# A change to a kernel

A Trainium2 kernel in raw Bass. Each change is traced through the code before it is run; then its result is given, and at the end why.

## The inputs

From the reference program:

~~~python
kernel_name = 'mk_gnn_resnorm_d4_gnn_r32_e7ddc2'
~~~

The reference program's inputs, by name, type and shape:

~~~text
x: float32 [3125, 96]
src: int32 [50000]
dst: int32 [50000]
edge_attr_32: float32 [50000, 32]
edge_weight: float32 [50000]
L1_gnn_W0: float32 [2, 96, 96]
L1_gnn_b0: float32 [2, 96]
L1_gnn_W1: float32 [2, 96, 96]
L1_gnn_b1: float32 [2, 96]
L1_gnn_W2: float32 [2, 192, 96]
L1_gnn_b2: float32 [2, 96]
L3_gnn_W1_msg: float32 [96, 96]
L3_gnn_W1_edge: float32 [32, 96]
L3_gnn_W1_root: float32 [96, 96]
L3_gnn_b1: float32 [96]
L3_gnn_W2_msg: float32 [96, 96]
L3_gnn_W2_edge: float32 [32, 96]
L3_gnn_W2_root: float32 [96, 96]
L3_gnn_b2: float32 [96]
~~~

## The kernel

This version passes the check below. Parts that the changes do not touch are left out, as marked.

~~~python
from contextlib import ExitStack, contextmanager
import concourse.bass as bass
from concourse import mybir
F32 = mybir.dt.float32
F16 = mybir.dt.float16
BF16 = mybir.dt.bfloat16
I32 = mybir.dt.int32
ALU = mybir.AluOpType
ACT = mybir.ActivationFunctionType
AX = mybir.AxisListType
RMAX = bass.bass_isa.ReduceOp.max
P = 128
# ... lines 13 to 19 stand in the diff
MORE = -(-T // 8) * 8
SLOTS = NW + MORE
SG = -(-SLOTS // P)
FG = NW // P
KEYS = NB * W
SPLIT = (0, 131, 261, T)
PARTS = len(SPLIT) - 1
MB = NB + PARTS
STEPS, ALPHA = 16, 0.1
GROUP = 4
# ... lines 30 to 42 stand in the diff
ECN = 2 * STEPS
# ... lines 44 to 51 stand in the diff
def stage(nc, tag):
    used = []
    def sem(name):
        used.append(nc.alloc_semaphore(f"{name}_{tag}"))
        return used[-1]
    with ExitStack() as c:
        yield c, sem
    nc.clear_and_free_semaphores(used)
    nc.all_engine_barrier()
class Names:
# ... lines 62 to 64 left out
        self.eng, self.sem, self.n = eng, sem, 0
# ... lines 66 to 69 left out
def carver(at):
    flat, at_byte = at.rearrange("p i n -> p (i n)"), [0]
    def take(name, shape, dtype):
        count = 1
        for n in shape[1:]:
            count *= n
        size = 2 if dtype == F16 else 4
        start = at_byte[0] // 2
        at_byte[0] += -(-count * size // 64) * 64
        assert at_byte[0] <= 2 * flat.shape[1]
        part = flat[0:shape[0], start:start + count * size // 2]
        part = part if dtype == F16 else part.bitcast(dtype)
        return part.rearrange("p (a b) -> p a b", b=shape[2]) if len(shape) == 3 else part
    return take
def bc_mid(ap, n):
    return ap.unsqueeze(1).to_broadcast([ap.shape[0], n, ap.shape[1]])
def blocks_of(ap):
    return ap.rearrange("p (i f) -> p i f", f=D)
# ... lines 88 to 123 left out
def prepare(nc, m, d):
    with stage(nc, "prepare") as (c, sem):
        sb = carver(m.at[:])
        dsti, srci = sb("dsti", [P, T], I32), sb("srci", [P, T], I32)
# ... lines 128 to 147 left out
        spread, srcs, headr = sem("places_spread"), sem("sources_loaded"), sem("heads_read")
        ahead, unset = sem("streams_before_loaded"), sem("first_stream_set")
# ... lines 150 to 162 left out
        slots, rows, offs = sem("slot_rows"), sem("slot_edges"), sem("offsets_stored")
# ... lines 164 to 166 left out
        def _(sp):
            sp.dma_start(dsti[:], d.dst_s).then_inc(edges, 16)
            sp.dma_start(srci[:], d.src_s).then_inc(srcs, 16)
            sp.dma_start(m.w[:], d.w_s).then_inc(srcs, 16)
            sp.wait_ge(unset, 1)
            sp.dma_start(prevs[1:P, 0:1], d.dst_s[0:P - 1, T - 1:T], allow_slow_non_contiguous=True).then_inc(ahead, 16)
# ... lines 173 to 177 left out
            sp.dma_start(srow[:], d.ptr.rearrange("(a n) -> a n", a=1).to_broadcast([P, 16 * NB])).then_inc(read, 16)
# ... lines 179 to 187 left out
        def _(g):
# ... lines 189 to 192 left out
            for k in range(SG):
                nc.gpsimd.indirect_dma_start(dg[:, k, :], None, d.dst_rows,
                                             bass.IndirectOffsetOnAxis(ti[:, k:k + 1], 0)).then_inc(rows, 16)
                nc.gpsimd.indirect_dma_start(sg[:, k, :], None, d.src_rows,
                                             bass.IndirectOffsetOnAxis(ti[:, k:k + 1], 0)).then_inc(rows, 16)
            g.wait_ge(rows, 32 * SG)
        @b.vector
        def _(v):
# ... lines 201 to 228 left out
            v.sem_inc(lowr, 1)
# ... lines 230 to 318 left out
        def _(a):
# ... lines 320 to 327 left out
        def _(pe):
            pe.wait_ge(consts, 1)
            nc.tensor.matmul(m.ps[:, 0, 0:NB], zero16[:], zero16[:, 0:NB], start=True, stop=False,
                             skip_group_check=True).then_inc(zeroed, 1)
            pe.wait_ge(zeroed, 1)
            pe.sem_inc(free, 2)
            for k in range(T // TURN):
                for h, (a, n) in enumerate(((0, HALF[0]), (HALF[0], HALF[1]))):
                    pe.wait_ge(lows, 2 * k + h + 1)
                    for j in range(a, a + n):
                        mm = nc.tensor.matmul(m.ps[:, 0, 0:NB], onelo[:, j, :],
# ... lines 339 to 347 left out
            for k in range(SG):
                nc.tensor.transpose(m.ps[:, 4 + k // 4, (k % 4) * P:(k % 4 + 1) * P], rel[:, k, :], m.ident[:])
                mm = nc.tensor.transpose(m.ps[:, 6 + k // 4, (k % 4) * P:(k % 4 + 1) * P], lof[:, k, :], m.ident[:])
            mm.then_inc(turned, 1)
def build_counts(nc, m, d):
    with stage(nc, "build") as (c, sem):
        sb = lambda n, s, t: c.enter_context(nc.sbuf_tensor(n, s, t))
# ... lines 355 to 361 left out
        onehot, product = sem("onehots"), sem("slot_products")
        copied, added = sem("pairs_copied"), sem("slots_added")
# ... lines 364 to 390 left out
            def onehots(s):
                if s >= RING:
                    v.wait_ge(product, s - RING + 1)
                nc.vector.tensor_scalar(onekey[:, s % RING, :], m.row16[:, 0:KEYS], m.keyT[:, s:s + 1], None,
                                        ALU.is_equal)
                nc.vector.tensor_scalar(oneplace[:, s % RING, :], m.row16[:, 0:P], m.lowT[:, s:s + 1], None,
                                        ALU.is_equal).then_inc(onehot, 1)
# ... lines 398 to 422 left out
def count_product(nc, m, parts, blk, bank, before=None):
# ... lines 424 to 426 left out
        mm = nc.tensor.matmul(m.ps[:, bank, 0:2 * D], m.at[:, s, blk * P:(blk + 1) * P], parts[:, s, :],
                              start=(s == 0), stop=(s == NB - 1))
# ... lines 429 to 431 left out
        sb = lambda n, s, t: c.enter_context(nc.sbuf_tensor(n, s, t))
        parts = sb("parts", [P, 2, NB, 2 * D], F16)
# ... lines 434 to 439 left out
        un, scl = sb("un0", [P, 1], F32), sb("scl0", [P, 1], F32)
        chain, mx, amx, ready = sem("l0_chain"), sem("g_max"), sem("g_max_all"), sem("g_parts")
        prod, taken, high = sem("l0_products"), sem("l0_product_taken"), sem("high_part")
# ... lines 443 to 543 left out
def sage(nc, m, d, layer):
    with stage(nc, f"l1_{layer}") as (c, sem):
        sb = lambda n, s, t: c.enter_context(nc.sbuf_tensor(n + f"_{layer}", s, t))
# ... lines 547 to 551 left out
        parts = sb("nbparts", [P, NB, 2 * D], F16)
# ... lines 553 to 556 left out
        un, scl = sb("un1", [P, 1], F32), sb("scl1", [P, 1], F32)
        wl, chain = sem("sage_weights"), sem("sage_chain")
        turned, xcp, nbd, hsd = sem("x_turned"), sem("xT_copied"), sem("nb_product"), sem("hs_product")
        nbc, hsc, outd, outc = sem("nb_copied"), sem("hs_copied"), sem("self_out"), sem("self_out_taken")
        mx, amx, ready = sem("nb_max"), sem("nb_max_all"), sem("nb_parts")
        prod, aggc, aggt, aggtc = sem("agg_product"), sem("agg_copied"), sem("agg_turned"), sem("aggT_copied")
        outb, outbc, half = sem("agg_out"), sem("agg_out_taken"), sem("agg_half")
# ... lines 564 to 576 left out
        def _(g):
# ... lines 578 to 580 left out
        def _(a):
            for g in range(NG + 1):
# ... lines 583 to 588 left out
                if g >= 1:
# ... lines 590 to 595 left out
                    nc.scalar.activation(hsT[:, q % 2, 0:n], m.ps[0:D, 4 + q % 2, 0:n], ACT.Identity,
                                         bias=b1[:]).then_inc(hsc, 1)
# ... lines 598 to 606 left out
        def _(v):
# ... lines 608 to 660 left out
        def _(pe):
            for g in range(NG + 2):
# ... lines 663 to 669 left out
                if 1 <= g <= NG:
# ... lines 671 to 679 left out
                    for j in range(n):
                        mm = nc.tensor.matmul(m.ps[:, 2 + q % 2, j * D:(j + 1) * D], xT[:, q % 2, j * P:(j + 1) * P],
                                              w0[:], start=True, stop=True)
                    mm.then_inc(nbd, 1)
                if g >= 2:
# ... lines 685 to 688 left out
                    for j in range(n):
                        mm = nc.tensor.matmul(m.ps[:, 6 + q % 2, j * D:(j + 1) * D], hsT[:, q % 2, j * P:(j + 1) * P],
# ... lines 691 to 693 left out
            for i in range(NB + 2):
                if i < NB:
                    if i >= 4:
                        pe.wait_ge(aggc, i - 3)
                    count_product(nc, m, parts, i, i % 4).then_inc(prod, 1)
                if 1 <= i <= NB:
# ... lines 700 to 703 left out
                    nc.tensor.transpose(m.ps[0:D, 4 + q % 2, 0:P], agg[:, q % 2, :], m.ident[:]).then_inc(aggt, 1)
# ... lines 705 to 711 left out
def weighted_sum(nc, m, d):
    with stage(nc, "l2") as (c, sem):
        sb = lambda n, s, t: c.enter_context(nc.sbuf_tensor(n, s, t))
        R, CW = 6, 512
# ... lines 716 to 726 left out
        eld, wl = sem("edges_loaded3"), sem("conv_weights")
        srcti, srctf = sb("srcti", [P, T], I32), sb("srctf", [P, T], F32)
        srct = sb("srct", [P, T], F16)
# ... lines 730 to 733 left out
        used, farg = sem("weights_used"), sem("carried_x_gathered")
        whole, wided, wided_v = sem("sums_done"), sem("sums_copied"), sem("sums_copied_v")
# ... lines 736 to 738 left out
        def _(sp):
            rows = d.mt.rearrange("(k p a) -> p k a", p=P, a=NP)
            sp.dma_start(d.xt.rearrange("(i p) f -> p i f", p=P), m.x[:]).then_inc(xst, 16)
            for k in range(MB):
                if k >= R:
                    sp.wait_ge(used, k - R + 1)
                sp.dma_start(mt[:, k % R, :], rows[:, k, :]).then_inc(fetched[k % R], 16)
# ... lines 746 to 748 left out
                if k == R + 1:
                    sp.wait_ge(stm, 1)
                    sp.dma_start(d.srct.rearrange("(p c) -> p c", p=P), srct[:]).then_inc(sts, 16)
# ... lines 752 to 754 left out
        def _(g):
            g.wait_ge(xst, 16)
            for q in range(PARTS):
                nc.gpsimd.indirect_dma_start(far[:, q, :], None, d.xt,
                                             bass.IndirectOffsetOnAxis(m.carried[:, q:q + 1], 0)).then_inc(farg, 16)
            g.wait_ge(farg, 16 * PARTS)
        @b.vector
        def _(v):
# ... lines 763 to 793 left out
            nc.vector.tensor_scalar(srct[:], srctf[:], -float(MID), None, ALU.add).then_inc(stm, 1)
# ... lines 795 to 799 left out
            v.wait_ge(whole, 1)
# ... lines 801 to 810 left out
        def _(a):
            a.dma_start(m.srci[:], d.src_s).then_inc(wl, 16)
            for k in range(2):
                a.dma_start(m.wmr[:, k, 0:D], d.Wmsg[k]).then_inc(wl, 16)
                a.dma_start(m.wmr[:, k, D:2 * D], d.Wroot[k]).then_inc(wl, 16)
                for l in range(LIMBS):
                    a.dma_start(m.we[l * DE:(l + 1) * DE, k, :], d.Wedge[k]).then_inc(wl, 16)
                a.dma_start(m.bias[:, k, :], d.bias[k].rearrange("(a f) -> a f", a=1).to_broadcast([P, D])).then_inc(wl, 16)
            a.wait_ge(whole, 1)
            for q, n in CUTS[0::2]:
                nc.scalar.activation(wide[:, q:q + n], m.ps[0:D, q // CW, 0:n], ACT.Copy).then_inc(wided, 1)
            a.wait_ge(wl, 144 + 32 * (LIMBS - 1))
            square_root(nc, a, m, 6, m.st2[:])
        @b.tensor
        def _(pe):
            for k in range(MB):
                pe.wait_ge(fetched[k % R], 16 * (k // R) + 16)
                if k == NB:
                    pe.wait_ge(farg, 16 * PARTS)
                    pe.wait_ge(rep, 1)
                    nc.tensor.matmul(m.ps[0:D, 7, 0:P], mrep[:], m.ident[:], start=True, stop=True).then_inc(rowd, 1)
                rows = m.x[:, k, :] if k < NB else far[:, k - NB, :]
                for a, n in CUTS:
                    mm = nc.tensor.matmul(m.ps[0:D, a // CW, 0:n], rows, mt[:, k % R, a:a + n], start=(k == 0),
                                          stop=(k == MB - 1))
                mm.then_inc(used, 1)
            pe.wait_ge(used, MB)
            pe.sem_inc(whole, 1)
# ... lines 839 to 848 left out
class TableSems:
    def __init__(self, sem):
        self.turned, self.xcp = sem("x_turned"), sem("xT_copied")
        self.yd, self.yc = sem("y_product"), sem("y_copied")
def table_products(nc, pe, m, q, x, w, base, ready=None):
    for g in range(NG + 1):
        if g < NG:
            a, n = GROUPS[g]
# ... lines 857 to 860 left out
            for j in range(n):
                tr = nc.tensor.transpose(m.ps[0:D, 5 + g % 2, j * P:(j + 1) * P], x[:, a + j, :], m.ident[:])
            tr.then_inc(q.turned, 1)
        if g >= 1:
            p, (a, n) = g - 1, GROUPS[g - 1]
            pe.wait_ge(q.xcp, base + p + 1)
            if p >= 2:
                pe.wait_ge(q.yc, base + p - 1)
            for j in range(n):
                mm = nc.tensor.matmul(m.ps[:, p % 2, j * D:(j + 1) * D], m.xT[:, (a + j) * P:(a + j + 1) * P], w,
                                      start=True, stop=True)
            mm.then_inc(q.yd, 1)
def table_turned(nc, a_, m, q, base):
    for g, (a, n) in enumerate(GROUPS):
        a_.wait_ge(q.turned, base + g + 1)
        nc.scalar.activation(m.xT[:, a * P:(a + n) * P], m.ps[0:D, 5 + g % 2, 0:n * P], ACT.Copy).then_inc(q.xcp, 1)
def table_copy(nc, v, m, q, base, g):
    a, n = GROUPS[g]
    v.wait_ge(q.yd, base + g + 1)
    nc.vector.tensor_reduce(m.ymax[:, g:g + 1], m.ps[:, g % 2, 0:n * D], AX.X, ALU.max, apply_absolute_value=True)
    nc.vector.tensor_copy(m.ytab[:, a:a + n, :], blocks_of(m.ps[:, g % 2, 0:n * D])).then_inc(q.yc, 1)
# ... lines 882 to 969 stand in the diff
                sp.dma_start(out.rearrange("(i p) f -> p i f", p=P), m.x[:]).then_inc(ost, 16)
                sp.wait_ge(ost, 16)
        @b.gpsimd
        def _(g):
# ... lines 974 to 988 stand in the diff
            for r in rgd:
# ... lines 990 to 1058 stand in the diff
                    table_copy(nc, v, m, q, 0, g)
                v.wait_ge(q.yc, NG)
            do(nc.vector.tensor_reduce(gm[:], m.ymax[:], AX.X, ALU.max))
# ... lines 1062 to 1131 stand in the diff
            nc.vector.tensor_tensor_scan(carT[:, 1:P], m.mrow[:, 0:P - 1], lastT[:, 0:P - 1], -BIG,
# ... lines 1133 to 1146 stand in the diff
                do(nc.vector.tensor_tensor(rg[:, blk, :], rg[:, blk, :], cg[:, blk, :], ALU.max))
                do(nc.vector.tensor_tensor(rg[:, blk, :], rg[:, blk, :], bc_last(some[:, blk], D), ALU.mult))
                do(nc.vector.tensor_tensor(rg[:, blk, :], rg[:, blk, :], root[:, blk, :], ALU.add))
                do(nc.vector.scalar_tensor_tensor(m.y[:, blk, :], rg[:, blk, :], 0.01, rg[:, blk, :], ALU.mult,
                                                  ALU.max))
                if layer == 0:
                    v.sem_inc(ydone, 1)
                    while sum(GROUPS[copied]) <= g * ENDS:
                        table_copy(nc, v, m, q, NG, copied)
                        copied += 1
                if layer == 1:
                    do(nc.vector.tensor_tensor(m.y[:, blk, :], m.y[:, blk, :], m.x[:, blk, :], ALU.add))
                    centre(nc, do, m, m.y, rg, blk)
            if layer == 0:
                for g in range(copied, NG):
                    table_copy(nc, v, m, q, NG, g)
                v.wait_ge(q.yc, 2 * NG)
            if layer == 1:
                scale_by_deviation(nc, v, do, m, m.x, m.y, 7)
                v.sem_inc(res, 1)
        @b.tensor
# ... lines 1168 to 1173 stand in the diff
                for j in range(n):
# ... lines 1175 to 1239 stand in the diff
                    i = g * ENDS + j
                    mm = nc.tensor.matmul(m.ps[:, g, j * D:(j + 1) * D], m.sel[:, i * P:(i + 1) * P], carr[:],
                                          start=True, stop=True)
                mm.then_inc(cgd, 1)
            if layer == 0:
                table_products(nc, pe, m, q, m.y, m.wmr[:, 1, 0:D], NG,
                               lambda i: pe.wait_ge(ydone, i // ENDS + 1))
def program(nc, x, src_s, dst_s, w_s, src_rows, dst_rows, eaT, src_t, W0, b0, W1, b1, W2, b2,
            Wm1, We1, Wr1, c1, Wm2, We2, Wr2, c2, out):
# ... lines 1249 to 1253 left out
    d.Wmsg, d.Wedge, d.Wroot, d.bias = [Wm1, Wm2], [We1, We2], [Wr1, Wr2], [c1, c2]
    d.ptr, d.off = dram("ptr", [16 * NB], F32), dram("off", [SG * P], I32)
    d.mt = dram("weight_matrix", [MB * P * NP], F32)
    d.xt, d.yt = dram("x_table", [NP, D], F32), dram("y_table", [NP, D], F32)
    d.eas = dram("edge_limbs", [LIMBS, DE, T, P], BF16)
    d.run, d.srct = dram("run_max", [EP, D], F32), dram("sources_by_tile", [EP], F16)
    with ExitStack() as c:
        sb = lambda n, s, t: c.enter_context(nc.sbuf_tensor(n, s, t))
        m = Names()
        m.ps = c.enter_context(nc.psum_tensor("ps", [P, 8, 512], F32))
        m.x = sb("x_sb", [P, NB, D], F32)
        m.row, m.row16, m.col = sb("row", [P, 256], F32), sb("row16", [P, 256], F16), sb("col", [P, 1], F32)
        m.ident, m.ident16 = sb("ident", [P, P], F32), sb("ident16", [P, P], F16)
        m.upper, m.neglow16 = sb("upper", [P, P], F32), sb("neglow16", [P, P], F16)
        m.ones, m.ones16 = sb("ones", [P, P], F32), sb("ones16", [P, P], F16)
# ... lines 1269 to 1274 left out
        m.before, m.carried = sb("before", [P, PARTS], F32), sb("carried", [P, PARTS], I32)
        with ExitStack() as with_at:
            m.at = with_at.enter_context(nc.sbuf_tensor("at", [P, NB, NP], F16))
# ... lines 1278 to 1290 left out
        m.srci = sb("srci_sb", [P, T], I32)
        m.brk = sb("brk", [P, T], F32)
        m.mrow = sb("mrow", [D, P], F32)
        m.endi, m.streami = sb("endi", [P, NB], I32), sb("streami", [P, NB], I32)
        m.sel = sb("stream_selector", [P, NP], F32)
        m.xT, m.ytab = sb("xT_sb", [D, NP], F32), sb("ytab", [P, NB, D], F32)
        m.wmr, m.we = sb("w_msg_root", [D, 2, 2 * D], F32), sb("w_edge", [LIMBS * DE, 2, D], F32)
        m.bias = sb("conv_bias", [P, 2, D], F32)
        m.last_stream = sb("last_stream", [P, NB], F32)
        m.nocarry, m.some = sb("nocarry", [P, NB], F32), sb("some", [P, NB], F32)
        m.shift, m.unshift = sb("shift", [P, NB], F32), sb("unshift", [P, NB], F32)
# ... lines 1302 to 1305 left out
def kernel(x, src, dst, edge_attr_32, edge_weight, L1_gnn_W0, L1_gnn_b0, L1_gnn_W1, L1_gnn_b1, L1_gnn_W2,
# ... lines 1307 to 1311 left out
    def padded(a, rows, value=0):
# ... lines 1313 to 1317 left out
    ea = padded(edge_attr_32, EP).reshape(P, T, DE)
# ... lines 1319 to 1330 left out
    for name, a in arrays.items():
        a = np.ascontiguousarray(a)
        feeds["in_" + name] = a
        args.append(nc.dram_tensor("in_" + name, a.shape, mybir.dt.from_np(a.dtype), kind="ExternalInput").ap())
    args.append(nc.dram_tensor("out", (NP, D), F32, kind="ExternalOutput").ap())
    program(nc, *args)
    got = run_bass_kernel_spmd(nc, [feeds], core_ids=[0])
    return got.results[0]["out"][:N]
~~~

## The check

Each version is built for the chip and then run in the instruction-level simulator with its race detector on. The run must end, and the outputs must be finite and agree with the reference within bounds. A version can fail by a data race, a semaphore race, a deadlock, NaN or inf, wrong values, a read of memory that it has not written, or a refusal by the build. The simulator fills memory that was never written with NaN and refuses most reads of bytes that still belong to an earlier tile.

## Change 1, to the kernel above

~~~diff
--- before.py
+++ after.py
@@ -13,7 +13,8 @@
 N, D, E, DE = 3125, 96, 50000, 32
 NB = -(-N // P)
 NP = NB * P
-T = -(-E // P)
+TURN = 28
+T = -(-E // (P * TURN)) * TURN
 EP = T * P
 W = 8
 NW = -(-N // (2 * W)) * 2
@@ -30,13 +31,16 @@
 GROUPS = [(a, min(GROUP, NB - a)) for a in range(0, NB, GROUP)]
 NG = len(GROUPS)
 ENDS = 5
-HALF = (9, 8)
-TURN = sum(HALF)
-assert T % TURN == 0
+HALF = (TURN // 2, TURN // 2)
 TN = T // TURN
-PICKED = (0, 3, 6, 9, 12)
-NPK = len(PICKED)
-PK = NPK * P
+PICKS = 8
+PBANKS = PICKS // 2
+EBANKS = 8 - PBANKS
+PK = PICKS * P
+EGROUPS = [(a, min(5, TURN - a)) for a in range(PICKS, TURN, 5)]
+NEG = len(EGROUPS)
+ESTART = {a: e for e, (a, n) in enumerate(EGROUPS)}
+STORES = ((0, EGROUPS[2][0]), (EGROUPS[2][0], TURN - EGROUPS[2][0]))
 MID = 1600
 BY_ACT = (1, 5, 8, 12, 15, 19, 22)
 LIMBS = 3
@@ -44,8 +48,6 @@
 EC = DE * EP // P // ECN
 BY_DVE = tuple(b for b in range(NB) if b not in BY_ACT)
 SPLIT_B = 13
-REST = tuple(j for j in range(TURN) if j not in PICKED)
-NR = len(REST)
 EPS = 1e-5
 BIG = 1.0e30
 @contextmanager
@@ -882,88 +884,60 @@
 def edge_conv(nc, m, d, layer, out):
     with stage(nc, f"conv_{layer}") as (c, sem):
         sb = lambda n, s, t: c.enter_context(nc.sbuf_tensor(n + f"_c{layer}", s, t))
-        root = sb("root", [P, NB, D], F32)
-        ea = sb("ea", [LIMBS * DE, TURN, P], BF16)
+        root, scaledy = sb("root", [P, NB, D], F32), sb("y_scaled", [P, NB, D], F32)
+        ea = sb("ea", [LIMBS * DE, 2, TURN, P], BF16)
         wl, wrest = sb("w_limbs", [LIMBS * DE, LIMBS, D], BF16), sb("w_rest", [LIMBS * DE, D], F32)
-        rows, pairs = sb("rows", [P, TURN, D], F32), sb("picked_pairs", [P, NPK, 2, D], F32)
-        eap = sb("ea_picked", [LIMBS * DE, NPK, P], BF16)
-        run = sb("run", [P, TURN, D], F32)
-        whole = sb("whole_messages", [P, 4, D], F32)
-        slot = [j % 3 for j in range(TURN - 1)] + [3]
+        msg, pairs = sb("messages", [P, 2, TURN, D], F32), sb("picked_pairs", [P, PICKS, 2, D], F32)
         carT, carr, lastT = sb("carT", [D, P], F32), sb("carr", [P, D], F32), sb("lastT", [D, P], F32)
-        rg, cg = sb("rg", [P, NB, D], F32), sb("cg", [P, NB, D], F32)
         parts = sb("yparts", [P, NB, 2 * D], F16)
         hot = sb("source_onehots", [P, NB, PK], F16)
-        srcb, gap = sb("sources_spread", [P, 2, NPK, P], F16), sb("source_gaps", [P, PK], F16)
+        after = carver(hot[:])
+        rg, cg, qrep = after("rg", [P, NB, D], F32), after("cg", [P, NB, D], F32), after("stream_rep", [P, NB, P], F32)
+        srcb, gap = sb("sources_spread", [P, 2, PICKS, P], F16), sb("source_gaps", [P, PK], F16)
         gm, ga, wm = sb("gmc", [P, 1], F32), sb("gac", [P, 1], F32), sb("wmax", [LIMBS * DE, 1], F32)
         un, scl = sb("unc", [P, 1], F32), sb("sclc", [P, 1], F32)
         some = sb("some_unscaled", [P, NB], F32)
         q, chain, ydone = TableSems(sem), sem("conv_chain"), sem("ends_done")
-        mx, amx, scaled = sem("y_max"), sem("y_max_all"), sem("y_scaled")
-        split, wscaled = sem("y_parts"), sem("edge_weights_scaled")
+        mx, amx, scales, scaled = sem("y_max"), sem("y_max_all"), sem("scale_known"), sem("y_scaled")
+        highs, split, wscaled = sem("y_high_parts"), sem("y_parts"), sem("edge_weights_scaled")
         yst, eal = sem("y_stored"), [sem("ea_a"), sem("ea_b")]
-        got = {j: sem(f"row_{j}_gathered") for j in range(TURN) if j not in PICKED}
+        got = [[sem(f"rows_{side}_{g}_gathered") for g in range(NEG)] for side in "ab"]
         srcl = [sem("sources_a_loaded"), sem("sources_b_loaded")]
         hotv, hota, gapd = sem("onehots_by_vector"), sem("onehots_by_scalar"), sem("gaps")
         used, closed, picked = sem("onehots_used"), sem("picked_terms_added"), sem("rows_picked")
-        eapl = sem("ea_picked_loaded")
-        runz = sem("run_cleared")
-        msg, ran, rst = sem("edge_terms"), sem("running_max"), [sem("run_a"), sem("run_b")]
-        summed = sem("messages_summed")
+        paired, seeded = sem("pairs_added"), sem("first_maximum_set")
+        terms, added, ran = sem("edge_terms"), sem("edge_terms_added"), sem("running_max")
+        rst = [[sem(f"run_{side}_{h}_stored") for h in range(2)] for side in "ab"]
         lt, sc, ct, cc = sem("last_turned"), sem("carries"), sem("carry_turned"), sem("carry_copied")
         rgd = [sem(f"ends_gathered_{g}") for g in range(NB // ENDS)]
         cgd, res, ost = sem("carries_selected"), sem("result"), sem("out_stored")
         rd, rc = sem("root_product"), sem("root_copied")
-        if layer == 0:
-            qrep = sb("stream_rep", [P, NB, P], F32)
-            spread, ends, seld = sem("streams_spread"), sem("streams_in_rows"), sem("selector_made")
+        spread, ends, seld = sem("streams_spread"), sem("streams_in_rows"), sem("selector_made")
         b = c.enter_context(nc.Block())
-        spans = ((0, HALF[0]), (HALF[0], HALF[1]))
-        EB = 3
+        by_vector, by_scalar = len(BY_DVE), len(BY_ACT)
         @b.sync
         def _(sp):
             rdram = d.run.rearrange("(p t) f -> p t f", t=T)
             limbs = d.eas.rearrange("l q t e -> (l q) t e")
-            def load_picked_ea(k):
-                of = limbs[:, bass.ds(k * TURN, 3 * NPK), :].rearrange("q (i s) e -> q i s e", s=3)[:, :, 0, :]
-                sp.dma_start(eap[:], of).then_inc(eapl, 16)
-            def load_ea(k, h):
-                a, n = spans[h]
-                sp.dma_start(ea[:, a:a + n, :], limbs[:, bass.ds(k * TURN + a, n), :]).then_inc(eal[h], 16)
+            def load_ea(k):
+                sp.dma_start(ea[:, k % 2, :, :], limbs[:, k * TURN:(k + 1) * TURN, :]).then_inc(eal[k % 2], 16)
             def store_run(k, h):
-                a, n = spans[h]
-                sp.dma_start(rdram[:, bass.ds(k * TURN + a, n), :], run[:, a:a + n, :]).then_inc(rst[h], 16)
-            load_picked_ea(0)
-            for h in range(2):
-                load_ea(0, h)
-            sp.wait_ge(runz, 1)
-            for h in range(2):
-                store_run(0, h)
+                a, n = STORES[h]
+                sp.dma_start(rdram[:, k * TURN + a:k * TURN + a + n, :], msg[:, k % 2, a:a + n, :]).then_inc(rst[k % 2][h], 16)
+            load_ea(0)
+            load_ea(1)
             sp.wait_ge(scaled, 1)
-            sp.dma_start(d.yt.rearrange("(i p) f -> p i f", p=P), m.ytab[:]).then_inc(yst, 16)
-            sp.wait_ge(closed, NPK)
-            load_picked_ea(1)
-            def turn(k, more, ahead):
-                if more:
-                    sp.wait_ge(msg, NR * k + NR // 2)
-                    load_ea(k + 1, 0)
-                sp.wait_ge(ran, TURN * k + (TURN + spans[1][0]))
+            sp.dma_start(d.yt.rearrange("(i p) f -> p i f", p=P), scaledy[:]).then_inc(yst, 16)
+            for k in range(TN):
+                sp.wait_ge(ran, TURN * k + STORES[1][0] + 1)
                 store_run(k, 0)
-                if more:
-                    sp.wait_ge(msg, NR * k + NR)
-                    load_ea(k + 1, 1)
-                if ahead:
-                    sp.wait_ge(closed, NPK * k + 2 * NPK)
-                    load_picked_ea(k + 2)
-                sp.wait_ge(ran, TURN * k + 2 * TURN)
+                if k + 2 < TN:
+                    sp.wait_ge(terms, NEG * k + NEG)
+                    load_ea(k + 2)
+                sp.wait_ge(ran, TURN * k + TURN)
                 store_run(k, 1)
-            with sp.Fori(0, TN // 2 - 1) as k:
-                turn(2 * k, True, True)
-                turn(2 * k + 1, True, True)
-            for k in range(TN - 3, TN):
-                turn(k, k < TN - 1, k < TN - 2)
-            for r in rst:
-                sp.wait_ge(r, 16 * TN + 16)
+            for r in rst[0] + rst[1]:
+                sp.wait_ge(r, 16 * (TN // 2))
             sp.wait_ge(yst, 16)
             if layer == 1:
                 sp.wait_ge(res, 1)
@@ -974,15 +948,20 @@
             g.wait_ge(mx, 1)
             nc.gpsimd.partition_all_reduce(ga[:], gm[:], P, RMAX).then_inc(amx, 1)
             g.wait_ge(yst, 16)
-            for t in range(T):
-                if t % TURN in PICKED:
-                    continue
-                if t >= TURN:
-                    g.wait_ge(summed, TURN + t - TURN + 1)
-                nc.gpsimd.indirect_dma_start(rows[:, t % TURN, :], None, d.yt,
-                                             bass.IndirectOffsetOnAxis(m.srci[:, t:t + 1], 0)).then_inc(got[t % TURN], 16)
-            for r in rst:
-                g.wait_ge(r, 16 * TN + 16)
+            for k in range(TN):
+                for e, (a, n) in enumerate(EGROUPS):
+                    for j in range(a, a + n):
+                        if k >= 2 and j == PICKS:
+                            g.wait_ge(rst[k % 2][0], 16 * (k // 2))
+                        if k >= 2 and j == STORES[1][0]:
+                            g.wait_ge(rst[k % 2][1], 16 * (k // 2))
+                        if k >= 1 and j == TURN - 1:
+                            g.wait_ge(ran, TURN * (k - 1) + 1)
+                        nc.gpsimd.indirect_dma_start(msg[:, k % 2, j, :], None, d.yt,
+                                                     bass.IndirectOffsetOnAxis(m.srci[:, k * TURN + j:k * TURN + j + 1],
+                                                                               0)).then_inc(got[k % 2][e], 16)
+            for r in rst[0] + rst[1]:
+                g.wait_ge(r, 16 * (TN // 2))
             for i in range(NB):
                 nc.gpsimd.indirect_dma_start(rg[:, i, :], None, d.run,
                                              bass.IndirectOffsetOnAxis(m.endi[:, i:i + 1], 0)).then_inc(rgd[i // ENDS], 16)
@@ -990,69 +969,65 @@
                 g.wait_ge(r, 16 * ENDS)
         @b.scalar
         def _(a_):
+            sources = d.srct.rearrange("(t e) -> t e", e=P)
+            def load_sources(k):
+                of = sources[k * TURN:k * TURN + PICKS, :]
+                a_.dma_start(srcb[:, k % 2, :, :], of.unsqueeze(0).to_broadcast([P, PICKS, P])).then_inc(srcl[k % 2], 16)
+            def onehots(k, blocks):
+                for b in blocks:
+                    n = BY_ACT.index(b)
+                    a_.wait_ge(srcl[k % 2], 16 * (k // 2) + 16)
+                    if k >= 1:
+                        a_.wait_ge(used, NB * (k - 1) + b + 1)
+                    nc.scalar.activation(gap[:], srcb[:, k % 2, :, :].rearrange("p i e -> p (i e)"), ACT.Abs,
+                                         bias=m.unshift[:, b:b + 1]).then_inc(gapd, 1)
+                    a_.wait_ge(gapd, by_scalar * k + n + 1)
+                    nc.scalar.activation(hot[:, b, :], gap[:], ACT.Relu, bias=1.0, scale=-1.0).then_inc(hota, 1)
+                    a_.wait_ge(hota, by_scalar * k + n + 1)
+            def take_rows(k):
+                for i in range(PBANKS):
+                    a_.wait_ge(closed, PBANKS * k + i + 1)
+                    if k >= 1:
+                        a_.wait_ge(paired, PBANKS * (k - 1) + i + 1)
+                    nc.scalar.activation(pairs[:, 2 * i:2 * i + 2, :, :].rearrange("p i a f -> p (i a f)"),
+                                         m.ps[:, i, 0:4 * D], ACT.Copy).then_inc(picked, 1)
+            low = [b for b in BY_ACT if b < SPLIT_B]
+            high = [b for b in BY_ACT if b >= SPLIT_B]
+            load_sources(0)
+            load_sources(1)
             if layer == 0:
                 table_turned(nc, a_, m, q, 0)
+            onehots(0, BY_ACT)
+            a_.wait_ge(scales, 1)
+            nc.scalar.activation(parts[:, :, 0:D], m.ytab[:], ACT.Copy, scale=scl[:]).then_inc(highs, 1)
+            a_.wait_ge(hotv, by_vector)
+            load_sources(2)
+            onehots(1, low)
+            take_rows(0)
+            for k in range(TN):
+                if k + 1 < TN:
+                    onehots(k + 1, high)
+                if k + 2 < TN:
+                    if k + 3 < TN:
+                        a_.wait_ge(hotv, by_vector * (k + 2))
+                        load_sources(k + 3)
+                    onehots(k + 2, low)
+                if k + 1 < TN:
+                    take_rows(k + 1)
+            if layer == 0:
                 nc.scalar.activation(qrep[:], bc_last(m.last_stream[:], P), ACT.Copy).then_inc(spread, 1)
-            sources = d.srct.rearrange("(t e) -> t e", e=P)
-            def load_sources(k, side):
-                of = sources[bass.ds(k * TURN, 3 * NPK), :].rearrange("(i s) e -> i s e", s=3)[:, 0, :]
-                a_.dma_start(srcb[:, side, :, :], of.unsqueeze(0).to_broadcast([P, NPK, P])).then_inc(srcl[side], 16)
-            def onehots(k, side, half, blocks):
-                for b in blocks:
-                    n = BY_ACT.index(b)
-                    a_.wait_ge(srcl[side], 16 * half + 16)
-                    if not (isinstance(k, int) and k == 0):
-                        a_.wait_ge(used, NB * k + (b + 1 - NB))
-                    nc.scalar.activation(gap[:], srcb[:, side, :, :].rearrange("p i e -> p (i e)"), ACT.Abs,
-                                         bias=m.unshift[:, b:b + 1]).then_inc(gapd, 1)
-                    a_.wait_ge(gapd, len(BY_ACT) * k + (n + 1))
-                    nc.scalar.activation(hot[:, b, :], gap[:], ACT.Relu, bias=1.0, scale=-1.0).then_inc(hota, 1)
-                    a_.wait_ge(hota, len(BY_ACT) * k + (n + 1))
-            def take_rows(k):
-                for i, j in enumerate(PICKED):
-                    a_.wait_ge(closed, NPK * k + (i + 1))
-                    if not (isinstance(k, int) and k == 0):
-                        a_.wait_ge(summed, TURN * k + (j + 1))
-                    nc.scalar.activation(pairs[:, i, :, :].rearrange("p a f -> p (a f)"), m.ps[:, i, 0:2 * D],
-                                         ACT.Copy).then_inc(picked, 1)
-            low = [b for b in BY_ACT if b < SPLIT_B]
-            high = [b for b in BY_ACT if b >= SPLIT_B]
-            def turn(k, half, odd, more, ahead):
-                if more:
-                    onehots(k + 1, 1 - odd, half + odd, high)
-                if ahead:
-                    a_.wait_ge(hotv, len(BY_DVE) * k + 2 * len(BY_DVE))
-                    if k_of_next(k):
-                        load_sources(k + 3, 1 - odd)
-                    onehots(k + 2, odd, half + 1, low)
-                if more:
-                    take_rows(k + 1)
-            k_of_next = lambda k: not isinstance(k, int) or k + 3 < TN
-            load_sources(0, 0)
-            load_sources(1, 1)
-            onehots(0, 0, 0, BY_ACT)
-            a_.wait_ge(hotv, len(BY_DVE))
-            load_sources(2, 0)
-            onehots(1, 1, 0, low)
-            take_rows(0)
-            with a_.Fori(0, TN // 2 - 1) as k:
-                turn(2 * k, k, 0, True, True)
-                turn(2 * k + 1, k, 1, True, True)
-            for k in range(TN - 3, TN):
-                turn(k, k // 2, k % 2, k < TN - 1, k < TN - 2)
-            if layer == 0:
                 table_turned(nc, a_, m, q, NG)
             if layer == 1:
                 square_root(nc, a_, m, 7, m.st2[:])
         @b.vector
         def _(v):
             do = Chain(v, chain)
-            def onehots(k, side, half, blocks):
+            def onehots(k, blocks):
                 for b in blocks:
-                    v.wait_ge(srcl[side], 16 * half + 16)
-                    if not (isinstance(k, int) and k == 0):
-                        v.wait_ge(used, NB * k + (b + 1 - NB))
-                    nc.vector.tensor_scalar(hot[:, b, :], srcb[:, side, :, :].rearrange("p i e -> p (i e)"),
+                    v.wait_ge(srcl[k % 2], 16 * (k // 2) + 16)
+                    if k >= 1:
+                        v.wait_ge(used, NB * (k - 1) + b + 1)
+                    nc.vector.tensor_scalar(hot[:, b, :], srcb[:, k % 2, :, :].rearrange("p i e -> p (i e)"),
                                             m.shift[:, b:b + 1], None, ALU.is_equal).then_inc(hotv, 1)
             if layer == 0:
                 for g in range(NG):
@@ -1062,70 +1037,59 @@
             do(nc.vector.tensor_reduce(wm[:], m.we[:, layer, :], AX.X, ALU.max, apply_absolute_value=True))
             do(nc.vector.tensor_scalar(wm[:], wm[:], 2.0 ** -20, None, ALU.mult))
             nc.vector.tensor_tensor(gm[0:LIMBS * DE, :], gm[0:LIMBS * DE, :], wm[:], ALU.max).then_inc(mx, 1)
-            nc.vector.memset(run[:], -BIG).then_inc(runz, 1)
-            onehots(0, 0, 0, BY_DVE)
-            for g, (a, n) in enumerate(GROUPS):
-                v.wait_ge(rd, g + 1)
-                nc.vector.tensor_tensor(root[:, a:a + n, :], blocks_of(m.ps[:, 2 + g % 2, 0:n * D]),
-                                        bc_mid(m.bias[:, layer, :], n), ALU.add).then_inc(rc, 1)
+            nc.vector.memset(msg[:, 1, TURN - 1, :], -BIG).then_inc(seeded, 1)
+            onehots(0, BY_DVE[:by_vector // 2])
             v.wait_ge(amx, 1)
             scale_of(nc, do, m, ga[:], scl[:], un[:])
-            nc.vector.tensor_scalar(m.ytab[:], m.ytab[:], scl[:], None, ALU.mult).then_inc(scaled, 1)
+            v.sem_inc(scales, 1)
+            nc.vector.tensor_scalar(scaledy[:], m.ytab[:], scl[:], None, ALU.mult).then_inc(scaled, 1)
             v.wait_ge(scaled, 1)
-            do(nc.vector.tensor_copy(parts[:, :, 0:D], m.ytab[:]))
-            nc.vector.tensor_tensor(parts[:, :, D:2 * D], m.ytab[:], parts[:, :, 0:D], ALU.subtract).then_inc(split, 1)
-            do(nc.vector.tensor_scalar(some[:], m.some[:], un[:], None, ALU.mult))
+            v.wait_ge(highs, 1)
+            nc.vector.tensor_tensor(parts[:, :, D:2 * D], scaledy[:], parts[:, :, 0:D], ALU.subtract).then_inc(split, 1)
+            onehots(0, BY_DVE[by_vector // 2:])
             do(nc.vector.tensor_scalar(wrest[:], m.we[:, layer, :], scl[0:LIMBS * DE, :], None, ALU.mult))
             for l in range(LIMBS - 1):
                 do(nc.vector.tensor_copy(wl[:, l, :], wrest[:]))
                 do(nc.vector.tensor_tensor(wrest[:], wrest[:], wl[:, l, :], ALU.subtract))
             nc.vector.tensor_copy(wl[:, LIMBS - 1, :], wrest[:]).then_inc(wscaled, 1)
-            if layer == 0:
-                for g, (a, n) in enumerate(GROUPS):
-                    v.wait_ge(ends, g + 1)
-                    nc.vector.tensor_scalar(m.sel[:, a * P:(a + n) * P], m.ps[:, 4 + g % 4, 0:n * P], m.col[:], None,
-                                            ALU.is_equal).then_inc(seld, 1)
+            do(nc.vector.tensor_scalar(some[:], m.some[:], un[:], None, ALU.mult))
             low = [b for b in BY_DVE if b < SPLIT_B]
             high = [b for b in BY_DVE if b >= SPLIT_B]
-            onehots(1, 1, 0, low)
-            v.wait_ge(runz, 1)
-            v.sem_inc(ran, TURN)
-            v.sem_inc(summed, TURN)
-            def turn(k, half, odd, more, ahead):
-                for j in range(TURN + 1):
-                    if j < TURN:
-                        if j in PICKED:
-                            i = PICKED.index(j)
-                            v.wait_ge(picked, NPK * k + (i + 1))
-                            nc.vector.tensor_tensor(whole[:, slot[j], :], pairs[:, i, 0, :], pairs[:, i, 1, :],
-                                                    ALU.add).then_inc(summed, 1)
-                        else:
-                            u = REST.index(j)
-                            v.wait_ge(msg, NR * k + (u + 1))
-                            v.wait_ge(got[j], 16 * k + 16)
-                            nc.vector.tensor_tensor(whole[:, slot[j], :], rows[:, j, :], m.ps[:, 5 + u % EB, 0:D],
-                                                    ALU.add).then_inc(summed, 1)
-                    if more and 1 <= j <= 8:
-                        onehots(k + 1, 1 - odd, half + odd,
-                                high[(j - 1) * len(high) // 8:j * len(high) // 8])
-                    if ahead and 9 <= j:
-                        onehots(k + 2, odd, half + 1, low[(j - 9) * len(low) // 9:(j - 8) * len(low) // 9])
-                    if j >= 1:
-                        e = j - 1
-                        for h, (a, n) in enumerate(spans):
-                            if e == a:
-                                v.wait_ge(rst[h], 16 * k + 16)
-                        v.wait_ge(summed, TURN * k + (e + 1 + TURN))
-                        v.wait_ge(ran, TURN * k + (e + TURN))
-                        nc.vector.scalar_tensor_tensor(run[:, e, :], run[:, (e - 1) % TURN, :],
-                                                       m.brk[:, bass.ds(k * TURN + e, 1)],
-                                                       whole[:, slot[e], :], ALU.add, ALU.max).then_inc(ran, 1)
-            with v.Fori(0, TN // 2 - 1) as k:
-                turn(2 * k, k, 0, True, True)
-                turn(2 * k + 1, k, 1, True, True)
-            for k in range(TN - 3, TN):
-                turn(k, k // 2, k % 2, k < TN - 1, k < TN - 2)
-            v.wait_ge(ran, T + TURN)
+            onehots(1, low)
+            v.wait_ge(seeded, 1)
+            def add_pairs(k, i):
+                v.wait_ge(picked, PBANKS * k + i + 1)
+                nc.vector.tensor_tensor(msg[:, k % 2, 2 * i:2 * i + 2, :], pairs[:, 2 * i:2 * i + 2, 0, :],
+                                        pairs[:, 2 * i:2 * i + 2, 1, :], ALU.add).then_inc(paired, 1)
+            def add_terms(k, e):
+                a, n = EGROUPS[e]
+                v.wait_ge(terms, NEG * k + e + 1)
+                v.wait_ge(got[k % 2][e], 16 * n * (k // 2 + 1))
+                nc.vector.tensor_tensor(msg[:, k % 2, a:a + n, :], msg[:, k % 2, a:a + n, :],
+                                        blocks_of(m.ps[:, PBANKS + (NEG * k + e) % EBANKS, 0:n * D]),
+                                        ALU.add).then_inc(added, 1)
+            for k in range(TN):
+                made = [(k + 1, b) for b in high if k + 1 < TN], [(k + 2, b) for b in low if k + 2 < TN]
+                made = [x for part in made for x in part]
+                if k >= 2:
+                    v.wait_ge(rst[k % 2][0], 16 * (k // 2))
+                for j in range(TURN):
+                    if j < PICKS:
+                        if j % 2 == 0:
+                            add_pairs(k, j // 2)
+                            v.wait_ge(paired, PBANKS * k + j // 2 + 1)
+                    elif j in ESTART:
+                        add_terms(k, ESTART[j])
+                        v.wait_ge(added, NEG * k + ESTART[j] + 1)
+                    if TURN * k + j >= 1:
+                        v.wait_ge(ran, TURN * k + j)
+                    prev = msg[:, k % 2, j - 1, :] if j else msg[:, 1 - k % 2, TURN - 1, :]
+                    nc.vector.scalar_tensor_tensor(msg[:, k % 2, j, :], prev, m.brk[:, TURN * k + j:TURN * k + j + 1],
+                                                   msg[:, k % 2, j, :], ALU.add, ALU.max).then_inc(ran, 1)
+                    for n, x in enumerate(made):
+                        if n * TURN // len(made) == j:
+                            onehots(x[0], [x[1]])
+            v.wait_ge(ran, T)
             v.wait_ge(lt, 1)
             do(nc.vector.tensor_copy(lastT[:], m.ps[0:D, 6, 0:P]))
             do(nc.vector.memset(carT[:, 0:1], -BIG))
@@ -1133,14 +1097,22 @@
                                          ALU.add, ALU.max).then_inc(sc, 1)
             v.wait_ge(ct, 1)
             nc.vector.tensor_copy(carr[:], m.ps[:, 7, 0:D]).then_inc(cc, 1)
+            for g, (a, n) in enumerate(GROUPS):
+                v.wait_ge(rd, g + 1)
+                nc.vector.tensor_tensor(root[:, a:a + n, :], blocks_of(m.ps[:, 2 + g % 2, 0:n * D]),
+                                        bc_mid(m.bias[:, layer, :], n), ALU.add).then_inc(rc, 1)
+            if layer == 0:
+                for g, (a, n) in enumerate(GROUPS):
+                    v.wait_ge(ends, g + 1)
+                    nc.vector.tensor_scalar(m.sel[:, a * P:(a + n) * P], m.ps[:, 4 + g % 2, 0:n * P], m.col[:], None,
+                                            ALU.is_equal).then_inc(seld, 1)
             for g in range(NB // ENDS):
                 blk = slice(g * ENDS, (g + 1) * ENDS)
                 v.wait_ge(cgd, g + 1)
                 do(nc.vector.tensor_tensor(cg[:, blk, :], blocks_of(m.ps[:, g, 0:ENDS * D]),
                                            bc_last(m.nocarry[:, blk], D), ALU.add))
+            v.wait_ge(rc, NG)
             copied = 0
-            if layer == 0:
-                v.wait_ge(yst, 16)
             for g in range(NB // ENDS):
                 blk = slice(g * ENDS, (g + 1) * ENDS)
                 v.wait_ge(rgd[g], 16 * ENDS)
@@ -1168,6 +1140,57 @@
         def _(pe):
             if layer == 0:
                 table_products(nc, pe, m, q, m.x, m.wmr[:, 0, 0:D], 0)
+                pe.wait_ge(q.yc, NG)
+            def pick(k, b):
+                if b in BY_ACT:
+                    pe.wait_ge(hota, by_scalar * k + BY_ACT.index(b) + 1)
+                else:
+                    pe.wait_ge(hotv, by_vector * k + BY_DVE.index(b) + 1)
+                for i in range(PICKS):
+                    if b == 0 and k >= 1 and i % 2 == 0:
+                        pe.wait_ge(picked, PBANKS * (k - 1) + i // 2 + 1)
+                    at = 2 * D * (i % 2)
+                    mm = nc.tensor.matmul(m.ps[:, i // 2, at:at + 2 * D], hot[:, b, i * P:(i + 1) * P], parts[:, b, :],
+                                          start=(b == 0 and i % 2 == 0), stop=False, skip_group_check=True)
+                mm.then_inc(used, 1)
+            def close(k):
+                pe.wait_ge(eal[k % 2], 16 * (k // 2) + 16)
+                for i in range(PICKS):
+                    at = 2 * D * (i % 2)
+                    for l in range(LIMBS):
+                        mm = nc.tensor.matmul(m.ps[:, i // 2, at:at + D], ea[:, k % 2, i, :], wl[:, l, :], start=False,
+                                              stop=(l == LIMBS - 1 and i % 2 == 1), skip_group_check=True)
+                    if i % 2:
+                        mm.then_inc(closed, 1)
+            def edge_terms(k, e):
+                a, n = EGROUPS[e]
+                pe.wait_ge(eal[k % 2], 16 * (k // 2) + 16)
+                if NEG * k + e >= EBANKS:
+                    pe.wait_ge(added, NEG * k + e - EBANKS + 1)
+                for j in range(n):
+                    for l in range(LIMBS):
+                        mm = nc.tensor.matmul(m.ps[:, PBANKS + (NEG * k + e) % EBANKS, j * D:(j + 1) * D],
+                                              ea[:, k % 2, a + j, :], wl[:, l, :], start=(j == 0 and l == 0),
+                                              stop=(j == n - 1 and l == LIMBS - 1), skip_group_check=True)
+                mm.then_inc(terms, 1)
+            pe.wait_ge(split, 1)
+            for b in range(NB):
+                pick(0, b)
+            pe.wait_ge(wscaled, 1)
+            close(0)
+            for k in range(TN):
+                done = 0
+                for e in range(NEG):
+                    edge_terms(k, e)
+                    if k + 1 < TN:
+                        upto = -(-(e + 1) * NB // NEG)
+                        for b in range(done, upto):
+                            pick(k + 1, b)
+                        done = upto
+                if k + 1 < TN:
+                    close(k + 1)
+            pe.wait_ge(ran, T)
+            nc.tensor.transpose(m.ps[0:D, 6, 0:P], msg[:, (TN - 1) % 2, TURN - 1, :], m.ident[:]).then_inc(lt, 1)
             for g, (a, n) in enumerate(GROUPS):
                 if g >= 2:
                     pe.wait_ge(rc, g - 1)
@@ -1175,65 +1198,20 @@
                     mm = nc.tensor.matmul(m.ps[:, 2 + g % 2, j * D:(j + 1) * D], m.xT[:, (a + j) * P:(a + j + 1) * P],
                                           m.wmr[:, layer, D:2 * D], start=True, stop=True)
                 mm.then_inc(rd, 1)
+                if g == 1:
+                    pe.wait_ge(sc, 1)
+                    nc.tensor.transpose(m.ps[:, 7, 0:D], carT[:], m.ident[0:D, 0:D]).then_inc(ct, 1)
             if layer == 0:
-                pe.wait_ge(q.yc, NG)
                 pe.wait_ge(spread, 1)
                 for g, (a, n) in enumerate(GROUPS):
-                    if g >= 4:
-                        pe.wait_ge(seld, g - 3)
+                    if g >= 2:
+                        pe.wait_ge(seld, g - 1)
                     for j in range(n):
-                        mm = nc.tensor.matmul(m.ps[:, 4 + g % 4, j * P:(j + 1) * P], qrep[:, a + j, :], m.ident[:],
+                        mm = nc.tensor.matmul(m.ps[:, 4 + g % 2, j * P:(j + 1) * P], qrep[:, a + j, :], m.ident[:],
                                               start=True, stop=True)
                     mm.then_inc(ends, 1)
                 pe.wait_ge(seld, NG)
             pe.wait_ge(rc, NG)
-            pe.wait_ge(split, 1)
-            pe.wait_ge(wscaled, 1)
-            def pick(k, b):
-                if b in BY_ACT:
-                    pe.wait_ge(hota, len(BY_ACT) * k + (BY_ACT.index(b) + 1))
-                else:
-                    pe.wait_ge(hotv, len(BY_DVE) * k + (BY_DVE.index(b) + 1))
-                for i in range(NPK):
-                    if b == 0 and not (isinstance(k, int) and k == 0):
-                        pe.wait_ge(picked, NPK * k + (i + 1 - NPK))
-                    one = hot[:, b, i * P:(i + 1) * P]
-                    mm = nc.tensor.matmul(m.ps[:, i, 0:2 * D], one, parts[:, b, :], start=(b == 0), stop=False)
-                mm.then_inc(used, 1)
-                if b == NB - 1:
-                    pe.wait_ge(eapl, 16 * k + 16)
-                    for i in range(NPK):
-                        for l in range(LIMBS):
-                            mm = nc.tensor.matmul(m.ps[:, i, 0:D], eap[:, i, :], wl[:, l, :], start=False,
-                                                  stop=(l == LIMBS - 1))
-                        mm.then_inc(closed, 1)
-            for b in range(NB):
-                pick(0, b)
-            def turn(k, more):
-                done = 0
-                for u, j in enumerate(REST):
-                    for h, (a, n) in enumerate(spans):
-                        if u == h * NR // 2:
-                            pe.wait_ge(eal[h], 16 * k + 16)
-                    pe.wait_ge(summed, TURN * k + (TURN + REST[u - EB] + 1 if u >= EB else REST[u - EB] + 1))
-                    for l in range(LIMBS):
-                        mm = nc.tensor.matmul(m.ps[:, 5 + u % EB, 0:D], ea[:, j, :], wl[:, l, :], start=(l == 0),
-                                              stop=(l == LIMBS - 1))
-                    mm.then_inc(msg, 1)
-                    if more:
-                        upto = min(NB, -(-(u + 1) * NB // NR))
-                        for b in range(done, upto):
-                            pick(k + 1, b)
-                        done = upto
-            with pe.Fori(0, TN // 2 - 1) as k:
-                turn(2 * k, True)
-                turn(2 * k + 1, True)
-            for k in range(TN - 3, TN):
-                turn(k, k < TN - 1)
-            pe.wait_ge(ran, T + TURN)
-            nc.tensor.transpose(m.ps[0:D, 6, 0:P], run[:, TURN - 1, :], m.ident[:]).then_inc(lt, 1)
-            pe.wait_ge(sc, 1)
-            nc.tensor.transpose(m.ps[:, 7, 0:D], carT[:], m.ident[0:D, 0:D]).then_inc(ct, 1)
             pe.wait_ge(cc, 1)
             for g in range(NB // ENDS):
                 for j in range(ENDS):
~~~

### Trace

1. Hunks in order.
 - Constants: `TURN = 28`, `T = 392`, `TN = 14`, `HALF = (14, 14)`, `PICKS = 8`, `PBANKS = EBANKS = 4`, `PK = 1024`, `EGROUPS` starting at 8, 13, 18, 23 (five each), `NEG = 4`, `STORES = ((0, 18), (18, 10))`. `REST`/`NR` go.
 - Tensors: `msg` (two sides of 28 rows) replaces `rows`, `run`, `whole`; `scaledy` is new; `ea` is doubled; `rg`, `cg`, `qrep` are carved from `hot`.
 - Sync: loops unrolled, stores taken from `msg`. GpSimd: gathers land in `msg`.
 - Scalar: high parts made here, `take_rows` per bank, `qrep` late. Vector: in-place adds and scan, root and selector late.
 - PE: picks in banks 0-3, edge terms in 4-7, root products after the scan.

2. Sizes. Old `TURN` is 17, old `T` 391. `MORE` was 392 and stays 392, `SG` stays 7, EC becomes 392, `SPLIT` parts are 131, 130, 131. `T // TURN` is exactly 14. The prepare lines that size rings by `TURN` are left out.

3. Space per partition in the stage: `root` 9600, `scaledy` 9600, `ea` 14336, `wl` and `wrest` 960, `msg` 21504, `pairs` 6144, `carT`/`carr`/`lastT` 1408, `parts` 9600, `hot` 51200, `srcb` 4096, `gap` 2048, and small ones: about 130.6 KB. Printed persistent tensors come to roughly 56 KB, and hidden ones (`m.y` among them) cannot be summed. Against about 208 KiB there appears to be room, but the total cannot be formed.

4. Carver: 9600 + 9600 + 12800 = 32000 bytes within 51200. Can the aliases overwrite a live one-hot?
 - `rg` is gathered after every `rst` reaches 112. That needs `ran`, which needs `paired`, `picked`, and `closed` for turn 13, and `closed` follows the last pick.
 - `qrep` follows `take_rows(13)` on Scalar, which waits `closed` up to 56. The Trainium skill's TensorE page says MATMULs complete in program order, so all reads of `hot` are over.
 - `cg` follows `cgd`. All three are ordered.

5. Scale start-up. Vector runs `scale_of`, then `v.sem_inc(scales, 1)`. Could the increment pass before `scl` lands? It rests on `Chain`, whose body is left out; the neighbouring `v.sem_inc(ydone, 1)` rests on the same wait in `do`. Scalar writes `parts[:, :, 0:D]` with `scale=scl[:]`; a [128,1] pointer scale is a legal ACTIVATE operand. Vector waits `scaled` and `highs` before the subtraction, and PE waits `split`. `m.ytab` is no longer a DMA source, so losing `v.wait_ge(yst, 16)` before the second `table_copy` leaves the Scalar read, settled by `highs`, and Vector's own read, settled by `scaled`.

6. One-hot order on Vector: half of turn 0, the rest of turn 0, turn 1 low, then in loop k turn k+1 high and turn k+2 low. There are 9 low and 9 high blocks, so `by_vector * k + index + 1` matches issue order. Scalar likewise has 7 per turn. Refills of `hot[:, b]` for k wait `used >= 25*(k-1)+b+1`.
 `srcb`: `load_sources(k + 3)` overwrites side (k+1)%2 after `hotv >= 18*(k+2)` on Vector and after Scalar's own `hota` wait. For k = 0 that is 36, all of turns 0 and 1.

7. Does that wait deadlock? `made` has 18 entries; high blocks sit at j = 0 to 12, low blocks from j = 14. Vector reaches j = 12 in turn 0 needing `picked` 1 to 4 (from `take_rows(0)`, already issued) and `terms` 1. PE in turn 0 does terms 0, picks 0-6, terms 1, picks 7-12, terms 2, picks 13-18, terms 3, picks 19-24. Picks 13-18 need blocks made by j = 6. Low blocks of turn 2 need picks of turn 1 with b < 13, done before terms 2. Scalar's `take_rows(1)` comes last and needs `close(1)`, after pick 24. In turn 7 the only extra waits are `added` of turn 6 and `picked` of turn 7, both earlier. At k = 12 nothing is made for turn 14, and k = 13 makes nothing. No cycle.

8. Banks 0-3: `start=(b == 0 and i % 2 == 0)` opens a bank of 384 columns; the odd half finds clear bits and overwrites, and later picks add. The PSUM page of the Trainium skill gives exactly this idiom for disjoint columns. `close` adds into columns 0-95 or 192-287, and `closed` rises after both halves. Scalar then reads 0:384. The next pick with b = 0 waits `picked >= 4*(k-1)+i//2+1`, so no one writes a bank under read.

9. Banks 4-7: bank 4 + (4k+e)%4 takes 480 columns with one start. From count 4 on, PE waits `added >= 4k+e-3`. Table transposes in banks 5 and 6 ended with the `q.xcp` waits; banks 0 and 1 are closed by the new `pe.wait_ge(q.yc, NG)`.

10. `msg` reuse. Rows 8-17 of turn k >= 2 wait `rst[k % 2][0] >= 16*(k//2)`: turn 2 waits 16, the store of turn 0. That store waited `ran >= 28k+19`, so scan 18, which reads row 17, is over too. Rows 18-27 wait the second store. Row 27 is also the next turn's predecessor; `g.wait_ge(ran, TURN * (k - 1) + 1)` covers it, and for k = 1 it protects the `-BIG` seed. Vector's rows 0-7 wait the first store at the top of the turn.

11. Gather counts: five DMAs give 80 per group and turn; turn k waits 80*(k//2+1). Can turn k+2 help meet it? Its gathers follow a store of turn k, which follows that wait. Closed.

12. Scan: row j waits `paired` or `added` and `ran >= 28k+j`; k = 0, j = 0 reads the seed after `seeded`. The last turn is side 1, and PE transposes `msg[:, 1, 27, :]` after `ran` 392.

13. `ea`: the load for k+2 waits `terms >= 4k+4`; `close(k)` came earlier on PE. `eal` values are 16, 32 and so on to 112. Final `rst` is 7 stores per side, 112.

14. Tail: PE does `lt`, root 0 and 1, waits `sc`, transposes into bank 7, then root 2 waits `rc` 1. Vector supplies `sc`, takes `ct`, then the root loop; no cycle. Selector banks 4 and 5 wait `seld`, and `rc`/`seld` at 7 precede the carry products in banks 0-4. Root reads `m.xT` before PE issues the y transposes that allow its rewriting.

15. Weighing: no printed line yields a race, a stall or a stale read. The riskiest new access is the gather into row 27, closed by the `ran` wait in step 10. Residual risk lies in the hidden space total and in prepare lines using `TURN` and `T`. The forecast is a pass.

Verdict before the run: it passes the check (chance of passing: 75 in 100).

### Result

The version passed the check.

## Why change 1 passed

A near version failed with a data race:

~~~text
RaceCondition: Single-core race (core 0)
WRITE(messages_c0) without proper synchronization with prior op READ(messages_c0) which is DVE instruction #4262, but this WRITE is only synchronized with DVE instructions through #4259. The current op is SDMA packets on SWDGE queue 0 (qPoolDynamic) engines 0,1,2,3,4,5,6,7,8,9,10,11,12,13,14,15 (#458 on engine 0).
[cut]
~~~

From that version to this one:

~~~diff
--- before.py
+++ after.py
@@ -930,5 +930,5 @@
             sp.dma_start(d.yt.rearrange("(i p) f -> p i f", p=P), scaledy[:]).then_inc(yst, 16)
             for k in range(TN):
-                sp.wait_ge(ran, TURN * k + STORES[1][0])
+                sp.wait_ge(ran, TURN * k + STORES[1][0] + 1)
                 store_run(k, 0)
                 if k + 2 < TN:
~~~

The tightest spot is row 17 of `msg`, the last row of the first store: `STORES` is ((0, 18), (18, 10)). Scan 17 writes row 17 and raises `ran` to 28k+18. Scan 18 then reads that row as `prev = msg[:, k % 2, j - 1, :]`. GpSimd refills row 17 for turn k+2 once `g.wait_ge(rst[k % 2][0], 16 * (k // 2))` passes, so that store's start must imply that scan 18 is over.

`sp.wait_ge(ran, TURN * k + STORES[1][0] + 1)` does this: it asks for 28k+19, the increment of scan 18.

The near version asked for 28k+18. Its store, and through `rst` its gather, was ordered only after scan 17. The message fits: a `qPoolDynamic` write to `messages_c0` is ordered with DVE only through #4259, while #4262 still reads. Likely #4259 is scan 17 and #4262 scan 18; the message does not name the row.

The rule comes from the code and the message: a row is free only when its last reader on Vector, here the next row's scan, has been waited for.

Row 27 carries the same risk across turns. `g.wait_ge(ran, TURN * (k - 1) + 1)` closes it; its removal is not run.

On a chip. No chip run of this version is shown, and a pass in the simulator leaves that open.

The trace in hindsight. The forecast was right. Step 10 decided it: "That store waited `ran >= 28k+19`, so scan 18, which reads row 17, is over too" is the very order that the near version lacked, and 18 + 1 = 19 recounts. Step 7 has one false sentence: `added` and `picked` are not the only extra waits of turn 7, since from turn 2 on Vector also waits `rst[k % 2][0]`; in turn 7 that is the first store of turn 5, which is earlier, so its finding of no cycle stands. The last step named the gather into row 27 as riskiest; the near run shows row 17 just as tight. Step 3 left the space total open and step 2 the prepare lines that use `TURN` and `T`; the pass settles both for the checker. Step 5 rested on the body of `Chain`, which is left out; the pass supports it.

To carry over. When a scan runs in place and its rows are stored and then refilled by DMA, check that the store or refill waits for the scan of the row after the last one stored, since that scan still reads it.
